# A change to a kernel

A Trainium2 kernel in Tile. Each change is traced through the code before it is run; then its result is given, and at the end why.

## The kernel

This version passes the check below.

~~~python
import itertools
from contextlib import ExitStack
import concourse.bass as bass
import concourse.tile as tile
from concourse import mybir
from concourse._compat import with_exitstack
from concourse.masks import make_identity
FP = mybir.dt.float32
BF = mybir.dt.bfloat16
I32 = mybir.dt.int32
AF = mybir.ActivationFunctionType
OP = mybir.AluOpType
AX = mybir.AxisListType
PSUM = bass.MemoryType.PSUM
P = 128
D = 256
KC = D // P
QB = 4
QW = QB * P
EPS = 1e-5
ROOM = 60.0
@with_exitstack
def kernel_body(
    ctx: ExitStack,
    tc: tile.TileContext,
    x: bass.AP,
    adj: bass.AP,
    adjT: bass.AP,
    w0: bass.AP,
    a0: bass.AP,
    wq1: bass.AP,
    bq1: bass.AP,
    wk1: bass.AP,
    bk1: bass.AP,
    wv1: bass.AP,
    bv1: bass.AP,
    w2: bass.AP,
    a2: bass.AP,
    wq3T: bass.AP,
    wk3T: bass.AP,
    out: bass.AP,
):
    nc = tc.nc
    N = x.shape[0]
    NT = N // P
    NB = N // QW
    def pool(stack, name, bufs, **kw):
        return stack.enter_context(tc.tile_pool(name=name, bufs=bufs, reuse_waits="tile", **kw))
    const = ctx.enter_context(tc.tile_pool(name="const", bufs=1))
    feat = ctx.enter_context(tc.tile_pool(name="feat", bufs=1))
    fin = ctx.enter_context(tc.tile_pool(name="fin", bufs=2))
    fin1 = ctx.enter_context(tc.tile_pool(name="fin1", bufs=1))
    ident = const.tile([P, P], FP, name="ident")
    make_identity(nc, ident)
    ones = const.tile([P, P], FP, name="ones")
    nc.vector.memset(ones, 1.0)
    nc.scalar.preload_act_table_set("natural_log_exp_and_others")
    X = feat.tile([P, NT, D + 1], FP, name="X")
    nc.vector.memset(X[:, :, D:], 1.0)
    xv = x.rearrange("(t p) d -> p t d", p=P)
    def load_x(b, n=QB):
        for k in range(b * QB, (b + 1) * QB, n):
            nc.sync.dma_start(X[:, k:k + n, :D], xv[:, k:k + n, :])
    def load_w(sb, w, eng):
        eng.dma_start(sb, w.rearrange("(c p) f -> p c f", p=P))
    def spread(pl, ap, dims, shape, name, eng):
        sb = pl.tile(shape, FP, name=name)
        eng.dma_start(sb, bass.AP(tensor=ap.tensor, offset=ap.offset, ap=[[0, P]] + dims))
        return sb
    def attach(pl, w_sb, a_src, a_dst, H, eng):
        d = D // H
        a_sb = [spread(pl, *vec, [P, H, d], f"a{n}", eng) for n, vec in enumerate((a_src, a_dst))]
        for n in range(2):
            for c in range(KC):
                prod = pl.tile([P, H, d], FP, name="prod")
                nc.vector.tensor_tensor(prod, w_sb[:, c, :D].rearrange("p (h d) -> p h d", h=H), a_sb[n], OP.mult)
                lo = D + n * H
                nc.vector.tensor_reduce(w_sb[:, c, lo:lo + H], prod, AX.X, OP.add)
    def transposed_block(sb, bank, b, copies=(nc.vector.tensor_copy, nc.scalar.copy)):
        xT = sb.tile([P, KC, QW], FP, name="xT")
        for c in range(KC):
            pt = bank()
            for k in range(QB):
                nc.tensor.transpose(pt[:, k * P:(k + 1) * P], X[:, b * QB + k, c * P:(c + 1) * P], ident)
            copies[c](xT[:, c, :], pt)
        return xT
    def one_row(mv, k, y):
        st = fin.tile([P, 6], FP, name="bn")
        nc.vector.bn_stats(st, y)
        nc.vector.bn_aggr(mv[:, k, :], st)
    def inverse_root(v, n):
        r = fin.tile([P, n], FP, name=f"r{n}")
        nc.scalar.activation(r, v, AF.Ln)
        nc.scalar.activation(r, r, AF.Exp, scale=-0.5)
        s = fin.tile([P, n], FP, name=f"s{n}")
        nc.vector.tensor_tensor(s, r, r, OP.mult)
        nc.vector.tensor_tensor(s, s, v, OP.mult)
        nc.vector.tensor_scalar(s, s, -0.5, 1.5, OP.mult, OP.add)
        nc.vector.tensor_tensor(r, r, s, OP.mult)
        return r
    def normalise(ys, mv):
        n = len(ys)
        v = fin.tile([P, n], FP, name=f"v{n}")
        nc.vector.tensor_scalar_add(v, mv[:, :, 1], EPS)
        r = inverse_root(v, n)
        for k, y in enumerate(ys):
            nc.vector.tensor_scalar(y, y, mv[:, k, 0:1], r[:, k:k + 1], OP.subtract, OP.mult)
    def layernorm_block(b, mv):
        normalise([X[:, b * QB + k, :D] for k in range(QB)], mv)
    def additive_values(sb, bank, b, w_sb, V, src, dst, H, slope):
        g = 1.0 - slope
        xT = transposed_block(sb, bank, b)
        for k in range(QB):
            t = b * QB + k
            pw = bank()
            for c in range(KC):
                nc.tensor.matmul(pw[:, :D + 2 * H], xT[:, c, k * P:(k + 1) * P], w_sb[:, c, :],
                                 start=(c == 0), stop=(c == KC - 1))
            nc.scalar.activation(src[:, t, :], pw[:, D:D + H], AF.Exp, scale=g)
            nc.scalar.activation(dst[:, t, :], pw[:, D + H:D + 2 * H], AF.Exp, scale=g)
            nc.scalar.activation(V[:, t, D:], pw[:, D + H:D + 2 * H], AF.Exp, scale=slope)
            nc.vector.tensor_tensor(V[:, t, :D].rearrange("p (h d) -> p h d", h=H),
                                    pw[:, :D].rearrange("p (h d) -> p h d", h=H),
                                    V[:, t, D:].unsqueeze(2).to_broadcast([P, H, D // H]), OP.mult)
    def take(po, rden, H):
        o = fin.tile([P, D], FP, name="o")
        heads = "p (h d) -> p h d"
        nc.vector.tensor_tensor(o.rearrange(heads, h=H), po.rearrange(heads, h=H),
                                rden.unsqueeze(2).to_broadcast([P, H, D // H]), OP.mult)
        return o
    def add_elu(o, b, k, mv):
        y = X[:, b * QB + k, :D]
        neg = fin1.tile([P, D], FP, name="neg")
        nc.vector.tensor_scalar_min(neg, o, 0.0)
        nc.scalar.activation(neg, neg, AF.Exp)
        nc.vector.scalar_tensor_tensor(o, neg, -1.0, o, OP.add, OP.max)
        nc.vector.tensor_tensor(y, y, o, OP.add)
        one_row(mv, k, y)
    def additive_heads(a_src, a_dst, H, slope, early):
        d = D // H
        G = P // H
        HC = H // 2
        MJ = 2
        mvs, kept = {}, {}
        with ExitStack() as lay:
            keep = pool(lay, "ga_keep", 1)
            V = keep.tile([P, NT, D + H], FP, name="V")
            src = keep.tile([P, NT, H], FP, name="src")
            dst = keep.tile([P, NT, H], FP, name="dst")
            w_sb = keep.tile([P, KC, D + 2 * H], FP, name="w0_sb")
            load_x(0, 2)
            load_w(w_sb[:, :, :D], w0, nc.scalar)
            attach(keep, w_sb, a_src, a_dst, H, nc.scalar)
            load_x(1)
            rp = pool(lay, "ga_row", 2)
            zp = pool(lay, "ga_z", 8)
            sb = pool(lay, "ga_sb", 2)
            mp = pool(lay, "ga_mask", 5)
            dr = pool(lay, "ga_dram", 2, space=bass.MemoryType.DRAM)
            ps = pool(lay, "ga_ps", 2, space=PSUM)
            pa = pool(lay, "ga_pa", 2, space=PSUM)
            edges = adjT.rearrange("(t p) i -> p t i", p=P)
            row, mask, acc, prob = {}, {}, {}, {}
            def bank():
                return ps.tile([P, QW], FP, name="g")
            def first_rows():
                row[0] = rp.tile([P, H, QW], FP, name="row")
                for h in range(H):
                    pr = bank()
                    for k in range(QB):
                        nc.tensor.transpose(pr[:, k * P:(k + 1) * P], src[:, k, h:h + 1].to_broadcast([P, P]), ident)
                    (nc.scalar.copy if h % 2 else nc.vector.tensor_copy)(row[0][:, h, :], pr)
            def rows(b):
                pr = bank()
                nc.tensor.transpose(pr[:QB * H, :P], src[:, b * QB:(b + 1) * QB, :].rearrange("p k h -> p (k h)"), ident)
                line = sb.tile([QB * H, P], FP, name="line")
                nc.scalar.copy(line, pr[:QB * H, :P])
                far = dr.tile([H, QB, P], FP, name="far")
                for k in range(QB):
                    nc.sync.dma_start(far[:, k, :], line[k * H:(k + 1) * H, :])
                row[b] = rp.tile([P, H, QW], FP, name="row")
                nc.sync.dma_start(row[b].rearrange("p h i -> p (h i)"),
                                  far.rearrange("h k i -> (h k i)").unsqueeze(0).to_broadcast([P, H * QW]))
            def weights(b, j):
                m = b, j // MJ
                if j % MJ == 0:
                    mask[m] = mp.tile([P, MJ, QW], I32, name="mask")
                    nc.sync.dma_start(mask[m], edges[:, j:j + MJ, b * QW:(b + 1) * QW])
                z = prob[b, j] = zp.tile([P, H, QW], FP, name="prob")
                for h in range(H):
                    nc.scalar.activation(z[:, h, :], row[b][:, h, :], AF.Relu, bias=-1.0, scale=dst[:, j, h:h + 1])
                nc.vector.scalar_tensor_tensor(z, z, 1.0, mask[m][:, j % MJ, :].unsqueeze(1).to_broadcast([P, H, QW]),
                                               OP.add, OP.mult)
            def sums(b, js):
                if js[0] == 0:
                    acc[b] = pa.tile([P, HC + 1, QW], FP, name="acc")
                for j in js:
                    for h in range(H):
                        lo = (h % 2) * d
                        nc.tensor.matmul(acc[b][lo:lo + d, h // 2, :], V[:, j, h * d:(h + 1) * d], prob[b, j][:, h, :],
                                         start=(j == 0), stop=(j == NT - 1))
                for j in js:
                    for h in range(H):
                        nc.tensor.matmul(acc[b][h * G:(h + 1) * G, HC, :], V[:, j, D + h:D + h + 1].to_broadcast([P, G]),
                                         prob[b, j][:, h, :], start=(j == 0), stop=(j == NT - 1))
                if js[-1] == NT - 1:
                    kept[b] = fin1.tile([P, HC + 1, QW], FP, name="kept")
                    for c in range(HC + 1):
                        (nc.vector.tensor_copy if c == 1 else nc.scalar.copy)(kept[b][:, c, :], acc[b][:, c, :])
                    mvs[b] = fin.tile([P, QB, 2], FP, name="mv")
            def outputs(bank, b, k):
                po = bank().rearrange("p (c f) -> p c f", f=P)
                for c in range(HC + 1):
                    nc.tensor.transpose(po[:, c, :], kept[b][:, c, k * P:(k + 1) * P], ident)
                rden = fin.tile([P, H], FP, name="rden")
                nc.vector.reciprocal(rden, po[:, HC, ::G])
                add_elu(take(po[:, :HC, :].rearrange("p c f -> p (c f)"), rden, H), b, k, mvs[b])
                if k == QB - 1:
                    layernorm_block(b, mvs[b])
            def prepare(b):
                if b + 2 < NB:
                    load_x(b + 2)
                additive_values(sb, bank, b, w_sb, V, src, dst, H, slope)
            prepare(0)
            first_rows()
            prepare(1)
            RUN = 4
            pairs = [(b, range(j, j + RUN)) for b in range(NB) for j in range(0, NT, RUN)]
            for i in range(len(pairs) + 1):
                if i < len(pairs):
                    b, js = pairs[i]
                    for j in js:
                        weights(b, j)
                    if b == 0 and js[0] // RUN + 2 < NB:
                        prepare(js[0] // RUN + 2)
                    if js[0] == RUN and b + 1 < NB:
                        rows(b + 1)
                    if b == 1 and js[0] == 4 * RUN:
                        early()
                if i:
                    b, js = pairs[i - 1]
                    sums(b, js)
                    if b and 1 <= js[0] // RUN <= QB:
                        outputs(bank, b - 1, js[0] // RUN - 1)
        def tail(bank):
            for k in range(QB):
                outputs(bank, NB - 1, k)
        return tail
    def additive_one(w_sb, slope, tail, op, follow):
        MJ = 4
        mvs, taken = {}, {}
        with ExitStack() as lay:
            keep = pool(lay, "gb_keep", 1)
            V = keep.tile([P, NT, D + 1], FP, name="V")
            src = keep.tile([P, NT, 1], FP, name="src")
            dst = keep.tile([P, NT, 1], FP, name="dst")
            row = keep.tile([P, N], FP, name="row")
            zp = pool(lay, "gb_z", 3)
            sb = pool(lay, "gb_sb", 2)
            mp = pool(lay, "gb_mask", 3)
            pa = pool(lay, "gb_pa", 1, space=PSUM)
            ps = pool(lay, "gb_ps", 4, space=PSUM)
            edges = adjT.rearrange("(t p) i -> p t i", p=P)
            mask, acc, prob = {}, {}, {}
            def bank():
                return ps.tile([P, QW], FP, name="g")
            def prepare(b):
                additive_values(sb, bank, b, w_sb, V, src, dst, 1, slope)
                pr = bank()
                for k in range(QB):
                    nc.tensor.transpose(pr[:, k * P:(k + 1) * P], src[:, b * QB + k, :].to_broadcast([P, P]), ident)
                nc.scalar.copy(row[:, b * QW:(b + 1) * QW], pr)
            def weights(b, j):
                cols = slice(b * QW, (b + 1) * QW)
                m = b, j // MJ
                if j % MJ == 0:
                    mask[m] = mp.tile([P, MJ, QW], I32, name="mask")
                    nc.sync.dma_start(mask[m], edges[:, j:j + MJ, cols])
                e = sb.tile([P, QW], FP, name="e")
                nc.scalar.activation(e, row[:, cols], AF.Relu, bias=-1.0, scale=dst[:, j, :])
                prob[b, j] = zp.tile([P, QW], FP, name="prob")
                nc.vector.scalar_tensor_tensor(prob[b, j], e, 1.0, mask[m][:, j % MJ, :], OP.add, OP.mult)
            def sums(b, j):
                if j == 0:
                    acc[b] = [bank() if b % 2 else pa.tile([P, QW], FP, name=f"acc{k}") for k in range(QB)]
                for k in range(QB):
                    nc.tensor.matmul(acc[b][k][:, :D + 1], prob[b, j][:, k * P:(k + 1) * P], V[:, j, :],
                                     start=(j == 0), stop=(j == NT - 1))
            def take_all(b):
                for k in range(QB):
                    rden = fin.tile([P, 1], FP, name="rden1")
                    nc.vector.reciprocal(rden, acc[b][k][:, D:D + 1])
                    taken[b, k] = op.tile([P, D], FP, name="o")
                    nc.vector.tensor_scalar_mul(taken[b, k], acc[b][k][:, :D], rden)
            def outputs(b, k):
                if k == 0:
                    mvs[b] = fin.tile([P, QB, 2], FP, name="mv")
                add_elu(taken[b, k], b, k, mvs[b])
                if k == QB - 1:
                    layernorm_block(b, mvs[b])
            def even_bank():
                n = next(turn) % QB
                return pa.tile([P, QW], FP, name=f"acc{n}")
            prepare(0)
            prepare(1)
            tail(bank)
            follow.start()
            turn = itertools.count()
            units = [(b, j) for b in range(NB) for j in range(NT)]
            for i in range(len(units) + 1):
                if i < len(units):
                    b, j = units[i]
                    weights(b, j)
                    if b == 0 and j % QB == 2 and j // QB + 2 < NB:
                        prepare(j // QB + 2)
                if i:
                    b, j = units[i - 1]
                    sums(b, j)
                    if b and j % 4 == 0 and j // 4 < QB:
                        outputs(b - 1, j // 4)
                    if b == NB - 1 and j % 5 == 3:
                        follow.prepare(even_bank, j // 5)
                    if j == NT - 1:
                        take_all(b)
        def tail(bank):
            for k in range(QB):
                outputs(NB - 1, k)
        return tail
    def multi_head_attention(w_sb, b_sb, tail, rows_of_den):
        H = 4
        d = D // H
        G = P // H
        MJ = 2
        W = KC * QW
        kept, den, rden = {}, {}, {}
        with ExitStack() as lay:
            keep = pool(lay, "mh_keep", 1)
            kT = keep.tile([P, KC, N], FP, name="kT")
            qT = keep.tile([P, KC, N], FP, name="qT")
            V = keep.tile([P, NT, D], FP, name="V")
            shift = keep.tile([P, 1], FP, name="shift")
            qscale = d ** -0.5
            with ExitStack() as pro:
                wp = pool(pro, "mh_w", 1)
                sb = pool(pro, "mh_in", 3)
                ps = pool(pro, "mh_ps", 8, space=PSUM)
                big = {n: wp.tile([P, NB, KC], FP, name=f"{n}big") for n in "qk"}
                xTs = {}
                def bank():
                    return ps.tile([P, QW], FP, name="g")
                def keys(b):
                    xT = xTs[b] = transposed_block(sb, bank, b, (nc.scalar.copy, nc.scalar.copy))
                    for n, to, scale in (("k", kT, 1.0), ("q", qT, qscale)):
                        for o in range(KC):
                            pk = bank()
                            for c in range(KC):
                                nc.tensor.matmul(pk, w_sb[n][:, c, o * P:(o + 1) * P], xT[:, c, :],
                                                 start=(c == 0), stop=(c == KC - 1))
                            part = to[:, o, b * QW:(b + 1) * QW]
                            nc.scalar.activation(part, pk, AF.Identity, bias=b_sb[n][:, o:o + 1], scale=scale)
                            nc.vector.tensor_reduce(big[n][:, b, o:o + 1], part, AX.X, OP.max,
                                                    apply_absolute_value=True)
                def values(b):
                    for k in range(0, QB, 2):
                        pv = bank().rearrange("p (k f) -> p k f", f=D)
                        for s in range(2):
                            for c in range(KC):
                                nc.tensor.matmul(pv[:, s, :], xTs[b][:, c, (k + s) * P:(k + s + 1) * P], w_sb["v"][:, c, :],
                                                 start=(c == 0), stop=(c == KC - 1))
                        nc.vector.tensor_tensor(V[:, b * QB + k:b * QB + k + 2, :], pv,
                                                b_sb["v"].unsqueeze(1).to_broadcast([P, 2, D]), OP.add)
                keys(0)
                tail(bank)
                values(0)
                for b in range(1, NB - 1):
                    keys(b)
                    if b < NB - 2:
                        values(b)
                keys(NB - 1)
                top = {}
                for n in "qk":
                    top[n] = wp.tile([P, KC], FP, name=f"{n}top")
                    nc.vector.tensor_reduce(top[n], big[n].rearrange("p b o -> p o b"), AX.X, OP.max)
                nc.vector.tensor_tensor(top["q"], top["q"], top["k"], OP.mult)
                most = wp.tile([P, KC * KC], FP, name="most")
                for r in range(KC):
                    half = slice(r * d, (r + 1) * d)
                    pm = bank()
                    nc.tensor.matmul(pm[:, :KC], ones[half, :], top["q"][half, :], start=True, stop=True)
                    nc.vector.tensor_copy(most[:, r * KC:(r + 1) * KC], pm[:, :KC])
                nc.vector.tensor_reduce(shift, most, AX.X, OP.max)
                nc.vector.tensor_scalar(shift, shift, -1.0, ROOM, OP.mult, OP.add)
                nc.vector.tensor_scalar_min(shift, shift, 0.0)
                values(NB - 2)
                values(NB - 1)
            zp = pool(lay, "mh_z", 7)
            mp = pool(lay, "mh_mask", 3)
            ps = pool(lay, "mh_pz", 3, space=PSUM)
            pa = pool(lay, "mh_pa", 1, space=PSUM)
            edges = adj.rearrange("(t p) i -> p t i", p=P)
            mask, acc, prob = {}, {}, {}
            dp = rows_of_den()
            def weights(b, j, c):
                cols = slice(b * QW, (b + 1) * QW)
                m = b, j // MJ
                if c == 0 and j % MJ == 0:
                    mask[m] = mp.tile([P, MJ, QW], I32, name="mask")
                    nc.sync.dma_start(mask[m], edges[:, j:j + MJ, cols])
                if c == 0 and j == 0:
                    den[b] = dp.tile([P, 3, W], FP, name="den")
                p = ps.tile([P, KC, QW], FP, name="p")
                for r in range(KC):
                    half = slice(r * d, (r + 1) * d)
                    nc.tensor.matmul(p[:, r, :], kT[half, c, j * P:(j + 1) * P], qT[half, c, cols],
                                     start=True, stop=True)
                nc.scalar.activation(p, p, AF.Exp, bias=shift)
                z = prob[b, j, c] = zp.tile([P, KC, QW], FP, name="prob")
                flat = z.rearrange("p r i -> p (r i)")
                nc.vector.tensor_tensor(z, p, mask[m][:, j % MJ, :].unsqueeze(1).to_broadcast([P, KC, QW]),
                                        OP.mult)
                if c == 0:
                    to = den[b][:, 0, :]
                    if j == 0:
                        nc.gpsimd.tensor_copy(to, flat)
                    else:
                        nc.gpsimd.tensor_tensor(to, to, flat, OP.add)
                else:
                    to = den[b][:, 1 + j % 2, :]
                    if j < 2:
                        nc.sync.dma_start(to, flat)
                    else:
                        nc.gpsimd.dma_start(to, flat, accum_op=OP.add)
            def sums(b, j, c):
                if c == 0 and j == 0:
                    acc[b] = pa.tile([P, KC, QW], FP, name="acc")
                for r in range(KC):
                    h = KC * c + r
                    nc.tensor.matmul(acc[b][r * d:(r + 1) * d, c, :], V[:, j, h * d:(h + 1) * d],
                                     prob[b, j, c][:, r, :], start=(j == 0), stop=(j == NT - 1))
                if j == NT - 1:
                    if c == 0:
                        kept[b] = fin1.tile([P, KC + 1, QW], FP, name="kept")
                    nc.scalar.copy(kept[b][:, c, :], acc[b][:, c, :])
            def row_sums(bank, b):
                s = kept[b]
                pd = bank()
                for h in range(H):
                    cols = slice((h % KC) * QW, (h % KC + 1) * QW)
                    parts = [den[b][:, n, cols] for n in ((0,) if h < KC else (1, 2))]
                    for n, part in enumerate(parts):
                        nc.tensor.matmul(pd[h * G:(h + 1) * G, :], ones[:, :G], part,
                                         start=(n == 0), stop=(n == len(parts) - 1))
                nc.scalar.copy(s[:, KC, :], pd)
            def reciprocals(bank, b):
                s = kept[b]
                pd = bank()
                for k in range(QB):
                    nc.tensor.transpose(pd[:, k * P:(k + 1) * P], s[:, KC, k * P:(k + 1) * P], ident)
                rden[b] = fin.tile([P, QB, H], FP, name="rden4")
                nc.vector.reciprocal(rden[b].rearrange("p k h -> p (k h)"), pd[:, ::G])
            def half(bank, b, k):
                po = bank().rearrange("p (k f) -> p k f", f=D)
                for i in range(2):
                    for c in range(KC):
                        nc.tensor.transpose(po[:, i, c * P:(c + 1) * P],
                                            kept[b][:, c, (k + i) * P:(k + i + 1) * P], ident)
                o = fin1.tile([P, 2, D], FP, name="oh")
                nc.vector.tensor_tensor(o.rearrange("p k (h d) -> p (k h) d", h=H),
                                        po.rearrange("p k (h d) -> p (k h) d", h=H),
                                        rden[b][:, k:k + 2, :].rearrange("p k h -> p (k h)").unsqueeze(2)
                                        .to_broadcast([P, 2 * H, d]), OP.mult)
                y = X[:, b * QB + k:b * QB + k + 2, :D]
                nc.vector.tensor_tensor(y, y, o, OP.add)
            def close(b):
                mv = fin.tile([P, QB, 2], FP, name="mv")
                for k in range(QB):
                    one_row(mv, k, X[:, b * QB + k, :D])
                layernorm_block(b, mv)
            def halves():
                p = ps.tile([P, KC, QW], FP, name="p")
                left = [p[:, r, :] for r in range(KC)]
                return lambda: left.pop(0)
            def finish(b, j):
                if j == 4:
                    row_sums(halves(), b)
                elif j == 6:
                    bank = halves()
                    reciprocals(bank, b)
                    half(bank, b, 0)
                elif j == 8:
                    half(halves(), b, 2)
                elif j == 10:
                    close(b)
            units = [(b, j + s, c) for b in range(NB) for j in range(0, NT, 2) for c in range(KC) for s in range(2)]
            RUN = 3
            groups = [units[i:i + RUN] for i in range(0, len(units), RUN)]
            with tc.manual_schedule(engines={mybir.EngineType.PE}):
                for i in range(len(groups) + 1):
                    if i < len(groups):
                        for u in groups[i]:
                            weights(*u)
                    if i:
                        for u in groups[i - 1]:
                            sums(*u)
                        for b, j, c in groups[i - 1]:
                            if b and c and not j % 2:
                                finish(b - 1, j)
        def tail(bank):
            b = NB - 1
            row_sums(bank, b)
            reciprocals(bank, b)
            half(bank, b, 0)
            half(bank, b, 2)
            close(b)
        return tail
    class Cosine:
        def __init__(self, stack):
            self.stack = stack
        def start(self):
            keep = self.stack.enter_context(tc.tile_pool(name="co_keep", bufs=1, side="right", reuse_waits="tile"))
            self.pool = self.stack.enter_context(tc.tile_pool(name="co_in", bufs=2, side="right", reuse_waits="tile"))
            self.T = keep.tile([P, 2, N], FP, name="T")
            self.w_sb = keep.tile([P, KC, 2 * P], FP, name="w3_sb")
            load_w(self.w_sb[:, :, :P], wq3T, nc.sync)
            load_w(self.w_sb[:, :, P:], wk3T, nc.sync)
        def prepare(self, bank, b):
            in_, w_sb, T = self.pool, self.w_sb, self.T
            xT = transposed_block(in_, bank, b)
            norm = in_.tile([P, QB, 2], FP, name="norm")
            rows = in_.tile([P, QB, 2, P], FP, name="rows")
            for k in range(QB):
                t = k % 2
                if t == 0:
                    pr = bank().rearrange("p (t n f) -> p t n f", t=2, f=P)
                for c in range(KC):
                    nc.tensor.matmul(pr[:, t, :, :], xT[:, c, k * P:(k + 1) * P], w_sb[:, c, :],
                                     start=(c == 0), stop=(c == KC - 1))
                for n in range(2):
                    sq = in_.tile([P, P], FP, name="sq")
                    nc.scalar.activation(sq, pr[:, t, n, :], AF.Square, accum_out=norm[:, k, n:n + 1])
                if t:
                    nc.vector.tensor_copy(rows[:, k - 1:k + 1], pr)
            v = in_.tile([P, QB * 2], FP, name="v")
            nc.vector.tensor_scalar_max(v, norm.rearrange("p k n -> p (k n)"), 1e-8)
            r = inverse_root(v, QB * 2)
            flat = rows.rearrange("p k n f -> p (k n) f")
            nc.vector.tensor_tensor(flat, flat, r.unsqueeze(2).to_broadcast([P, QB * 2, P]), OP.mult)
            for n in range(2):
                pt = bank()
                for k in range(QB):
                    nc.tensor.transpose(pt[:, k * P:(k + 1) * P], rows[:, k, n, :], ident)
                nc.scalar.copy(T[:, n, b * QW:(b + 1) * QW], pt)
    def cosine_attention(co, tail):
        MJ = 8
        T, in_ = co.T, co.pool
        with ExitStack() as lay:
            sb = pool(lay, "co_sb", 3)
            pz = pool(lay, "co_pz", 2, space=PSUM)
            ps = pool(lay, "co_ps", 2, space=PSUM)
            pa = pool(lay, "co_pa", 1, space=PSUM)
            edges = adjT.rearrange("(t p) i -> p t i", p=P)
            ov = out.rearrange("(t p) d -> p t d", p=P)
            mask, acc, prob = {}, {}, {}
            def bank():
                return ps.tile([P, QW], FP, name="g")
            def weights(b, j):
                cols = slice(b * QW, (b + 1) * QW)
                if j % MJ == 0:
                    mask[b, j // MJ] = sb.tile([P, MJ, QW], BF, name="mask")
                    nc.gpsimd.dma_start(mask[b, j // MJ], edges[:, j:j + MJ, cols])
                p = bank() if b and j % 2 else pz.tile([P, QW], FP, name="p")
                nc.tensor.matmul(p, T[:, 0, j * P:(j + 1) * P], T[:, 1, cols], start=True, stop=True)
                z = prob[b, j] = sb.tile([P, QW], FP, name="prob")
                nc.scalar.activation(z, p, AF.Exp)
                nc.vector.tensor_tensor(z, z, mask[b, j // MJ][:, j % MJ, :], OP.mult)
            def sums(b, j):
                if j == 0:
                    acc[b] = [pa.tile([P, D + 1], FP, name=f"acc{k}") for k in range(QB)]
                for k in range(QB):
                    nc.tensor.matmul(acc[b][k], prob[b, j][:, k * P:(k + 1) * P], X[:, j, :],
                                     start=(j == 0), stop=(j == NT - 1))
            def outputs(b, n):
                y = in_.tile([P, QB, D], FP, name="y")
                for k0 in range(0, QB, n):
                    mv = fin.tile([P, n, 2], FP, name=f"mv{n}")
                    for k in range(k0, k0 + n):
                        t = b * QB + k
                        rden = fin.tile([P, 1], FP, name="rden1")
                        nc.vector.reciprocal(rden, acc[b][k][:, D:])
                        nc.vector.tensor_scalar(y[:, k, :], acc[b][k][:, :D], rden, 0.5, OP.mult, OP.mult)
                        nc.vector.scalar_tensor_tensor(y[:, k, :], X[:, t, :D], 1.5, y[:, k, :], OP.mult, OP.add)
                        one_row(mv, k - k0, y[:, k, :])
                    normalise([y[:, k, :] for k in range(k0, k0 + n)], mv)
                    nc.sync.dma_start(ov[:, b * QB + k0:b * QB + k0 + n, :], y[:, k0:k0 + n, :])
            units = [(b, j) for b in range(NB) for j in range(NT)]
            LAG = 2
            for i in range(len(units) + LAG):
                if i < len(units):
                    b, j = units[i]
                    weights(b, j)
                    if (b, j) == (0, 1):
                        tail(bank)
                        co.prepare(bank, NB - 2)
                    elif (b, j) == (0, 12):
                        co.prepare(bank, NB - 1)
                if i >= LAG:
                    b, j = units[i - LAG]
                    sums(b, j)
                    if j == NT - 1:
                        outputs(b, QB if b < NB - 1 else 2)
    w2_sb = const.tile([P, KC, D + 2], FP, name="w2_sb")
    wm_sb, bm_sb = {}, {}
    with ExitStack() as weights1, ExitStack() as den1, ExitStack() as weights3:
        wp = weights1.enter_context(tc.tile_pool(name="w1", bufs=1, side="right"))
        def early():
            for n, w in (("q", wq1), ("k", wk1), ("v", wv1)):
                wm_sb[n] = wp.tile([P, KC, D], FP, name=f"w{n}_sb")
                load_w(wm_sb[n], w, nc.sync)
            for n, bias in (("q", bq1), ("k", bk1)):
                bm_sb[n] = wp.tile([P, KC], FP, name=f"b{n}_sb")
                nc.sync.dma_start(bm_sb[n], bias)
            nc.vector.tensor_scalar_mul(bm_sb["q"], bm_sb["q"], (D // 4) ** -0.5)
            bm_sb["v"] = spread(wp, bv1, [[1, D]], [P, D], "bv_sb", nc.sync)
            load_w(w2_sb[:, :, :D], w2, nc.sync)
            attach(wp, w2_sb, (a2, [[D, 1], [1, D]]), (a2[D:], [[D, 1], [1, D]]), 1, nc.sync)
        def rows_of_den():
            weights1.close()
            return den1.enter_context(tc.tile_pool(name="mh_den", bufs=2, side="right", reuse_waits="tile"))
        d0 = a0.shape[1] // 2
        src0 = [[2 * d0, 4], [1, d0]]
        tail = additive_heads((a0, src0), (a0[:, d0:], src0), 4, 0.2, early)
        tail = multi_head_attention(wm_sb, bm_sb, tail, rows_of_den)
        def last(bank):
            tail(bank)
            den1.close()
        op = weights3.enter_context(tc.tile_pool(name="gb_o", bufs=QB))
        co = Cosine(weights3)
        tail2 = additive_one(w2_sb, 0.01, last, op, co)
        cosine_attention(co, tail2)
def kernel(**inputs):
    import numpy as np
    import concourse.bacc as bacc
    from concourse.bass_utils import run_bass_kernel_spmd
    given = {name: np.asarray(a) for name, a in inputs.items()}
    arrays = {
        "x": given["x"],
        "adj": given["adj"],
        "adjT": given["adj"].T,
        "w0": given["L0_gnn_W"],
        "a0": given["L0_gnn_a"],
        "wq1": given["L1_gnn_Wq"],
        "bq1": given["L1_gnn_bq"].reshape(KC, P).T,
        "wk1": given["L1_gnn_Wk"],
        "bk1": given["L1_gnn_bk"].reshape(KC, P).T,
        "wv1": given["L1_gnn_Wv"],
        "bv1": given["L1_gnn_bv"],
        "w2": given["L2_gnn_W"],
        "a2": given["L2_gnn_a"].reshape(2 * D),
        "wq3T": given["L3_gnn_Wq"].T,
        "wk3T": given["L3_gnn_Wk"].T,
    }
    arrays = {f"in_{name}": np.ascontiguousarray(a) for name, a in arrays.items()}
    nc = bacc.Bacc("TRN2", target_bir_lowering=False, num_devices=1)
    args = [nc.dram_tensor(name, a.shape, mybir.dt.from_np(a.dtype), kind="ExternalInput").ap()
            for name, a in arrays.items()]
    out = nc.dram_tensor("out", arrays["in_x"].shape, FP, kind="ExternalOutput").ap()
    with tile.TileContext(nc) as tc:
        kernel_body(tc, *args, out)
    return run_bass_kernel_spmd(nc, [arrays], core_ids=[0]).results[0]["out"]
~~~

## The check

Each version is built for the chip and then run in the instruction-level simulator with its race detector on. The run must end, and the outputs must be finite and agree with the reference within bounds. A version can fail by a data race, a semaphore race, a deadlock, NaN or inf, wrong values, a read of memory that it has not written, or a refusal by the build. The simulator fills memory that was never written with NaN and refuses most reads of bytes that still belong to an earlier tile. Tile gives a tile its slot at its first write; tiles of one tag take their slots in the order in which the code first writes them, while other ready work may be reordered; a deadlock over slots is found when the kernel is built.

## Change 1, to the kernel above

~~~diff
--- before.py
+++ after.py
@@ -8,6 +8,7 @@
 FP = mybir.dt.float32
 BF = mybir.dt.bfloat16
 I32 = mybir.dt.int32
+U8 = mybir.dt.uint8
 AF = mybir.ActivationFunctionType
 OP = mybir.AluOpType
 AX = mybir.AxisListType
@@ -136,7 +137,7 @@
         nc.vector.scalar_tensor_tensor(o, neg, -1.0, o, OP.add, OP.max)
         nc.vector.tensor_tensor(y, y, o, OP.add)
         one_row(mv, k, y)
-    def additive_heads(a_src, a_dst, H, slope, early):
+    def additive_heads(a_src, a_dst, H, slope, early, narrow):
         d = D // H
         G = P // H
         HC = H // 2
@@ -237,6 +238,8 @@
                         rows(b + 1)
                     if b == 1 and js[0] == 4 * RUN:
                         early()
+                    if b and i % 2:
+                        narrow()
                 if i:
                     b, js = pairs[i - 1]
                     sums(b, js)
@@ -326,18 +329,19 @@
             for k in range(QB):
                 outputs(NB - 1, k)
         return tail
-    def multi_head_attention(w_sb, b_sb, tail, rows_of_den):
+    def multi_head_attention(w_sb, b_sb, tail, rows_of_den, narrow_edges):
         H = 4
         d = D // H
         G = P // H
-        MJ = 2
+        MJ = 4
+        NH = N // d
         W = KC * QW
         kept, den, rden = {}, {}, {}
         with ExitStack() as lay:
             keep = pool(lay, "mh_keep", 1)
             kT = keep.tile([P, KC, N], FP, name="kT")
             qT = keep.tile([P, KC, N], FP, name="qT")
-            V = keep.tile([P, NT, D], FP, name="V")
+            V = keep.tile([P, NH, P], FP, name="V")
             shift = keep.tile([P, 1], FP, name="shift")
             qscale = d ** -0.5
             with ExitStack() as pro:
@@ -361,14 +365,17 @@
                             nc.vector.tensor_reduce(big[n][:, b, o:o + 1], part, AX.X, OP.max,
                                                     apply_absolute_value=True)
                 def values(b):
-                    for k in range(0, QB, 2):
-                        pv = bank().rearrange("p (k f) -> p k f", f=D)
-                        for s in range(2):
+                    n = QW // d
+                    for k in range(0, n, QB):
+                        pv = bank().rearrange("p (k f) -> p k f", f=P)
+                        for s in range(QB):
                             for c in range(KC):
-                                nc.tensor.matmul(pv[:, s, :], xTs[b][:, c, (k + s) * P:(k + s + 1) * P], w_sb["v"][:, c, :],
-                                                 start=(c == 0), stop=(c == KC - 1))
-                        nc.vector.tensor_tensor(V[:, b * QB + k:b * QB + k + 2, :], pv,
-                                                b_sb["v"].unsqueeze(1).to_broadcast([P, 2, D]), OP.add)
+                                for r in range(KC):
+                                    nc.tensor.matmul(pv[r * d:(r + 1) * d, s, :], xTs[b][:, c, (k + s) * d:(k + s + 1) * d],
+                                                     w_sb["v"][:, c, r * P:(r + 1) * P],
+                                                     start=(c == 0), stop=(c == KC - 1))
+                        nc.vector.tensor_tensor(V[:, b * n + k:b * n + k + QB, :], pv,
+                                                b_sb["v"].unsqueeze(1).to_broadcast([P, QB, P]), OP.add)
                 keys(0)
                 tail(bank)
                 values(0)
@@ -393,63 +400,66 @@
                 nc.vector.tensor_scalar_min(shift, shift, 0.0)
                 values(NB - 2)
                 values(NB - 1)
-            zp = pool(lay, "mh_z", 7)
+            zp = pool(lay, "mh_z", 8)
             mp = pool(lay, "mh_mask", 3)
             ps = pool(lay, "mh_pz", 3, space=PSUM)
             pa = pool(lay, "mh_pa", 1, space=PSUM)
-            edges = adj.rearrange("(t p) i -> p t i", p=P)
             mask, acc, prob = {}, {}, {}
             dp = rows_of_den()
-            def weights(b, j, c):
+            def weights(b, j):
                 cols = slice(b * QW, (b + 1) * QW)
                 m = b, j // MJ
-                if c == 0 and j % MJ == 0:
-                    mask[m] = mp.tile([P, MJ, QW], I32, name="mask")
-                    nc.sync.dma_start(mask[m], edges[:, j:j + MJ, cols])
-                if c == 0 and j == 0:
+                if j % MJ == 0:
+                    mask[m] = mp.tile([P, MJ, QW], U8, name="mask")
+                    for c in range(KC):
+                        nc.sync.dma_start(mask[m][c * d:(c + 1) * d], narrow_edges(b, j, MJ))
+                if j == 0:
                     den[b] = dp.tile([P, 3, W], FP, name="den")
                 p = ps.tile([P, KC, QW], FP, name="p")
-                for r in range(KC):
-                    half = slice(r * d, (r + 1) * d)
-                    nc.tensor.matmul(p[:, r, :], kT[half, c, j * P:(j + 1) * P], qT[half, c, cols],
-                                     start=True, stop=True)
+                for c in range(KC):
+                    for r in range(KC):
+                        half = slice(r * d, (r + 1) * d)
+                        nc.tensor.matmul(p[c * d:(c + 1) * d, r, :], kT[half, c, j * d:(j + 1) * d], qT[half, c, cols],
+                                         start=True, stop=True)
                 nc.scalar.activation(p, p, AF.Exp, bias=shift)
-                z = prob[b, j, c] = zp.tile([P, KC, QW], FP, name="prob")
+                z = prob[b, j] = zp.tile([P, KC, QW], FP, name="prob")
                 flat = z.rearrange("p r i -> p (r i)")
                 nc.vector.tensor_tensor(z, p, mask[m][:, j % MJ, :].unsqueeze(1).to_broadcast([P, KC, QW]),
                                         OP.mult)
-                if c == 0:
+                if j % 2 == 0:
                     to = den[b][:, 0, :]
                     if j == 0:
                         nc.gpsimd.tensor_copy(to, flat)
                     else:
                         nc.gpsimd.tensor_tensor(to, to, flat, OP.add)
                 else:
-                    to = den[b][:, 1 + j % 2, :]
-                    if j < 2:
+                    to = den[b][:, 1 + j // 2 % 2, :]
+                    if j < 4:
                         nc.sync.dma_start(to, flat)
                     else:
                         nc.gpsimd.dma_start(to, flat, accum_op=OP.add)
-            def sums(b, j, c):
-                if c == 0 and j == 0:
+            def sums(b, j):
+                if j == 0:
                     acc[b] = pa.tile([P, KC, QW], FP, name="acc")
                 for r in range(KC):
-                    h = KC * c + r
-                    nc.tensor.matmul(acc[b][r * d:(r + 1) * d, c, :], V[:, j, h * d:(h + 1) * d],
-                                     prob[b, j, c][:, r, :], start=(j == 0), stop=(j == NT - 1))
-                if j == NT - 1:
-                    if c == 0:
-                        kept[b] = fin1.tile([P, KC + 1, QW], FP, name="kept")
-                    nc.scalar.copy(kept[b][:, c, :], acc[b][:, c, :])
+                    for c in range(KC):
+                        half = slice(c * d, (c + 1) * d)
+                        nc.tensor.matmul(acc[b][r * d:(r + 1) * d, c, :], V[half, j, r * d:(r + 1) * d],
+                                         prob[b, j][half, r, :], start=(j == 0), stop=(j == NH - 1))
+                if j == NH - 1:
+                    kept[b] = fin1.tile([P, KC + 1, QW], FP, name="kept")
+                    nc.scalar.copy(kept[b][:, 0, :], acc[b][:, 0, :])
+                    nc.vector.tensor_copy(kept[b][:, 1, :], acc[b][:, 1, :])
             def row_sums(bank, b):
                 s = kept[b]
                 pd = bank()
-                for h in range(H):
-                    cols = slice((h % KC) * QW, (h % KC + 1) * QW)
-                    parts = [den[b][:, n, cols] for n in ((0,) if h < KC else (1, 2))]
-                    for n, part in enumerate(parts):
-                        nc.tensor.matmul(pd[h * G:(h + 1) * G, :], ones[:, :G], part,
-                                         start=(n == 0), stop=(n == len(parts) - 1))
+                for n in range(3):
+                    for r in range(KC):
+                        for c in range(KC):
+                            h = KC * c + r
+                            half = slice(c * d, (c + 1) * d)
+                            nc.tensor.matmul(pd[h * G:(h + 1) * G, :], ones[half, :G],
+                                             den[b][half, n, r * QW:(r + 1) * QW], start=(n == 0), stop=(n == 2))
                 nc.scalar.copy(s[:, KC, :], pd)
             def reciprocals(bank, b):
                 s = kept[b]
@@ -481,30 +491,27 @@
                 left = [p[:, r, :] for r in range(KC)]
                 return lambda: left.pop(0)
             def finish(b, j):
-                if j == 4:
+                if j == 6:
                     row_sums(halves(), b)
-                elif j == 6:
+                elif j == 10:
                     bank = halves()
                     reciprocals(bank, b)
                     half(bank, b, 0)
-                elif j == 8:
+                elif j == 14:
                     half(halves(), b, 2)
-                elif j == 10:
+                elif j == 18:
                     close(b)
-            units = [(b, j + s, c) for b in range(NB) for j in range(0, NT, 2) for c in range(KC) for s in range(2)]
-            RUN = 3
-            groups = [units[i:i + RUN] for i in range(0, len(units), RUN)]
+            LAG = 3
+            units = [(b, j) for b in range(NB) for j in range(NH)]
             with tc.manual_schedule(engines={mybir.EngineType.PE}):
-                for i in range(len(groups) + 1):
-                    if i < len(groups):
-                        for u in groups[i]:
-                            weights(*u)
-                    if i:
-                        for u in groups[i - 1]:
-                            sums(*u)
-                        for b, j, c in groups[i - 1]:
-                            if b and c and not j % 2:
-                                finish(b - 1, j)
+                for i in range(len(units) + LAG):
+                    if i < len(units):
+                        weights(*units[i])
+                    if i >= LAG:
+                        b, j = units[i - LAG]
+                        sums(b, j)
+                        if b:
+                            finish(b - 1, j)
         def tail(bank):
             b = NB - 1
             row_sums(bank, b)
@@ -608,6 +615,17 @@
                     sums(b, j)
                     if j == NT - 1:
                         outputs(b, QB if b < NB - 1 else 2)
+    NJ = 16
+    slim = ctx.enter_context(tc.tile_pool(name="slim", bufs=1, space=bass.MemoryType.DRAM))
+    slim_edges = {}
+    todo = iter([(b, j) for b in range(NB) for j in range(0, 2 * NT, NJ)])
+    def narrow():
+        for b, j in itertools.islice(todo, 2):
+            slim_edges[b, j] = slim.tile([P // 2, NJ, QW], U8, name=f"edges{b}_{j}")
+            nc.gpsimd.dma_start(slim_edges[b, j],
+                                adj.rearrange("(t p) i -> p t i", p=P // 2)[:, j:j + NJ, b * QW:(b + 1) * QW])
+    def narrow_edges(b, j, n):
+        return slim_edges[b, j - j % NJ][:, j % NJ:j % NJ + n, :]
     w2_sb = const.tile([P, KC, D + 2], FP, name="w2_sb")
     wm_sb, bm_sb = {}, {}
     with ExitStack() as weights1, ExitStack() as den1, ExitStack() as weights3:
@@ -620,7 +638,11 @@
                 bm_sb[n] = wp.tile([P, KC], FP, name=f"b{n}_sb")
                 nc.sync.dma_start(bm_sb[n], bias)
             nc.vector.tensor_scalar_mul(bm_sb["q"], bm_sb["q"], (D // 4) ** -0.5)
-            bm_sb["v"] = spread(wp, bv1, [[1, D]], [P, D], "bv_sb", nc.sync)
+            bm_sb["v"] = wp.tile([P, P], FP, name="bv_sb")
+            for c in range(KC):
+                half = slice(c * P // KC, (c + 1) * P // KC)
+                nc.sync.dma_start(bm_sb["v"][half, :], bass.AP(tensor=bv1.tensor, offset=bv1.offset + c * P,
+                                                               ap=[[0, P // KC], [1, P]]))
             load_w(w2_sb[:, :, :D], w2, nc.sync)
             attach(wp, w2_sb, (a2, [[D, 1], [1, D]]), (a2[D:], [[D, 1], [1, D]]), 1, nc.sync)
         def rows_of_den():
@@ -628,8 +650,8 @@
             return den1.enter_context(tc.tile_pool(name="mh_den", bufs=2, side="right", reuse_waits="tile"))
         d0 = a0.shape[1] // 2
         src0 = [[2 * d0, 4], [1, d0]]
-        tail = additive_heads((a0, src0), (a0[:, d0:], src0), 4, 0.2, early)
-        tail = multi_head_attention(wm_sb, bm_sb, tail, rows_of_den)
+        tail = additive_heads((a0, src0), (a0[:, d0:], src0), 4, 0.2, early, narrow)
+        tail = multi_head_attention(wm_sb, bm_sb, tail, rows_of_den, narrow_edges)
         def last(bank):
             tail(bank)
             den1.close()
~~~

### Trace

1. Hunks in order.
- `U8` is added.
- `additive_heads` calls `narrow()` when `b and i % 2`.
- `multi_head_attention`: `MJ = 4`, `NH = N // d`, `V` becomes `[P, NH, P]`.
- `values`: 64-key tiles, PSUM `pv` split by partition halves, new bias layout.
- `mh_z` gets 8 slots; `weights(b, j)` uses a U8 `mask`, four score matmuls into `p`, new `den` indices.
- `sums`: four matmuls into `acc`, `stop` at `NH - 1`, two copies into `kept`.
- `row_sums`: twelve matmuls into one `pd`.
- `finish` points 6, 10, 14, 18; units `(b, j)` with `LAG = 3`.
- DRAM pool `slim`, `narrow`, `narrow_edges`.
- `bm_sb["v"]` becomes `[P, P]`, two DMAs; the calls are updated.

2. Size. N is not printed. The unchanged `follow.prepare(even_bank, j // 5)` runs for `j % 5 == 3`, and `cosine_attention` prepares `NB - 2` and `NB - 1` itself. With NT = 32, j = 3, 8, ..., 28 gives blocks 0 to 5, and NB = 8 adds 6 and 7. With NT = 16, block 2 would be prepared before its output exists. So N = 4096, NT = 32, NB = 8, NH = 64, d = 64, G = 32.

3. Does `narrow` cover every key that `narrow_edges` asks for? `todo` has 8 × 4 = 32 items (j = 0, 16, 32, 48). `pairs` has 64 entries; b ≥ 1 for i = 8..63, with 28 odd values, each taking 2 items. After 16 calls the list is spent and `islice` yields nothing. `b` is the one just set from `pairs[i]`. For j = 60: key `(b, 48)`, slice 12:16 of 16. All keys exist before layer 1 is traced. The int32 to uint8 cast is on `nc.gpsimd.dma_start`, which is where the Trainium skill, "DMA: Bandwidth & Descriptors", puts casting DMAs. Each has 64 × 16 runs of 512 elements. The mask load is uint8 to uint8 on `nc.sync`, no cast. `mask[p, jj, i]` = adj[(j+jj)·64 + p, b·512 + i] on both halves, the orientation of the old `edges`.

4. `values`. n = 8, k = 0, 4; `pv` is `[P, 4, 128]`, one bank. For s = 0: (c0, r0) `start` on partitions 0-63, (c0, r1) `start` on 64-127, then c1 accumulates on each. A `start` clears bits only on the quadrants written, so r1 leaves r0's group intact. s = 1 starts after s = 0 closed, and clearing bits keeps data. All operands start at partition 0 with K = 128, one row tile. `V[r·64 + q, j, f]` = value feature r·128 + f of key j·64 + q. The bias rows `half` c hold `bv1[c·P : c·P + P]`, matching r. Last write b = 7, k = 4: 60:64 of 64. Size per partition is 64 × 128 × 4 = 32 KiB, as before.

5. Scores in `weights`. `p` is two banks, bank r. Operands `kT[half r, c, ...]` and `qT[half r, c, cols]` start at partition r·64, so the row tile is r; the output is partitions c·64. Bank 0 only gets row tile 0, bank 1 only row tile 64, with two column tiles on disjoint quadrants. Head is features c·128 + r·64, h = 2c + r. `z[c·64 + q, r, i]` is head 2c + r, key q. The uint8 `mask` is converted on read by VectorE, one PSUM input only. No shared bank across row tiles here.

6. `sums`. `V[half c, j, r·64:(r+1)·64]` is feature c·128 + r·64, head 2c + r; `prob[half c, r, :]` is the same head. Output `acc[r·64.., c, :]`: bank c receives only row tile c·64. At j = 0 the two `start` writes in a bank lie on quadrants 0-1 and 2-3. The layout of `kept[:, c, :]` equals the old one. ScalarE reads bank 0 and VectorE bank 1, different banks.

7. `den`. j = 0 copies into slot 0, even j add. j = 1: `1 + 0 % 2` = 1, plain DMA; j = 3: `1 + 1 % 2` = 2, plain DMA; j = 5 → 1, j = 7 → 2, j = 63 → 2, accumulating. Each slot is written before it is added to, and all 64 tiles are counted. Tile orders these by the `den[b]` tile.

8. `row_sums`. `pd = bank()` is `p[:, 0, :]` from `halves()`, or one `g` tile in `tail`: one bank of `[128, 512]` fp32. The loop for n = 0:
- r0, c0: h = 0, operands at partition 0, output partitions 0-31.
- r0, c1: h = 2, operands `ones[64:128, :G]` and `den[b][64:128, ...]`, output 64-95.
- r1, c0: h = 1, row tile 0, output 32-63.
- r1, c1: h = 3, row tile 64, output 96-127.
n = 1 and 2 repeat. The arithmetic is right: each head owns a quadrant, and `start` at n = 0 clears that quadrant alone. The old code used `ones[:, :G]` on all 128 partitions, a single row tile.

9. Is the bank shared by two row tiles at once? Consecutive matmuls alternate between row tile 0 and row tile 64 and all write the bank of `pd`. The Trainium skill, "PSUM — Partial Sum Buffer", quotes AWS that different column tiles may share a bank on disjoint partitions, but different row tiles may not access one bank at the same time, and software must synchronise them. The Trainium skill, "TensorE: Matmul & The Clock Gate", reports that matmuls of different row groups run concurrently, starting about 4 ns apart. Between two TensorE instructions that write one tile Tile gives queue order only, and no line places a wait or another engine's access between h = 0 and h = 2. The point on the other side: the measured collision is for one bank × quadrant, and here the quadrants differ (row tile 0 writes 0 and 1, row tile 64 writes 2 and 3). The rule as quoted for row tiles is by bank, without that exception. The passing code keeps to it: the `most` loop takes `pm = bank()` per half, and the scores use `p[:, r, :]`. This is an unordered pair of writes into one bank, first met at `finish(0, 6)`.

10. Slots and order. `prob`: LAG 3 keeps 4 live of 8. `mask`: each lives 4 units, 3 slots. `den[b-1]` is read at j = 6 of b, long before `den[b+1]` needs its slot. `kept` (1 slot) of b-1 is last read at j = 14, before `kept[b]` at j = 63. `acc[b]` waits on the two copies, which depend on earlier matmuls and on the last uses of the previous `kept`. `halves()` takes a `p` slot whose earlier holder is freed by VectorE in `weights`. PSUM stays 3 × 2 + 2 = 8 banks. No cycle forms.

11. Space. `mh_z` grows 4096 B; `mask` falls from 4096 B to 2048 B a slot, 6144 B less; `bv_sb` halves. The total shrinks.

12. Weighing. Values, indices, initial writes, slots and space close. The one open fault is in `row_sums`: two row tiles writing one PSUM bank back to back with queue order only. It is present on every schedule, and nothing earlier fails. The doubt is whether the conflict is judged per bank or per quadrant; a per-quadrant judgement would let the version pass, and a builder check could refuse it earlier. The forecast is a PSUM bank conflict, reported as a data race.

Verdict before the run: it fails with a data race (chance of passing: 42 in 100).

### Result

The version passed the check. It also gave the right result on a Trainium2 chip.

## Why change 1 passed

A near version failed with a data race:

~~~text
PsumBankConflict: PSUM bank conflict (core 0): PE WRITE(acc_5633) and the earlier PE WRITE(acc_5633) both use PSUM bank 6, partitions 0-31, and nothing orders them: the earlier instruction is PE instruction #2506 and engine PE is only synchronized with PE instructions through #2497. PSUM collision: two Tensor Engine matmuls from different row tiles (stationary operands at SBUF partitions 0 and 64, tiling mode 64x64) write the same PSUM bank quadrant (partitions 0-63 and 0-63) without ordering. The PE array runs different row tiles of one tiling mode concurrently; on trn2 this is NRT error 1004 (PSUM_COLLISION) at 4 or more fp32 columns per matmul and silently wrong sums at 1-2 columns.
[cut]
~~~

From that version to this one (the hunks that bear on the fault; 6 others are left out):

~~~diff
--- before.py
+++ after.py
@@ -364,12 +366,15 @@
                                                     apply_absolute_value=True)
                 def values(b):
-                    for k in range(0, QB, 2):
-                        pv = bank().rearrange("p (k f) -> p k f", f=D)
-                        for s in range(2):
+                    n = QW // d
+                    for k in range(0, n, QB):
+                        pv = bank().rearrange("p (k f) -> p k f", f=P)
+                        for s in range(QB):
                             for c in range(KC):
-                                nc.tensor.matmul(pv[:, s, :], xTs[b][:, c, (k + s) * P:(k + s + 1) * P], w_sb["v"][:, c, :],
-                                                 start=(c == 0), stop=(c == KC - 1))
-                        nc.vector.tensor_tensor(V[:, b * QB + k:b * QB + k + 2, :], pv,
-                                                b_sb["v"].unsqueeze(1).to_broadcast([P, 2, D]), OP.add)
+                                for r in range(KC):
+                                    nc.tensor.matmul(pv[r * d:(r + 1) * d, s, :], xTs[b][:, c, (k + s) * d:(k + s + 1) * d],
+                                                     w_sb["v"][:, c, r * P:(r + 1) * P],
+                                                     start=(c == 0), stop=(c == KC - 1))
+                        nc.vector.tensor_tensor(V[:, b * n + k:b * n + k + QB, :], pv,
+                                                b_sb["v"].unsqueeze(1).to_broadcast([P, QB, P]), OP.add)
                 keys(0)
                 tail(bank)
@@ -397,29 +402,30 @@
                 values(NB - 1)
             zp = pool(lay, "mh_z", 8)
-            mp = pool(lay, "mh_mask", 4)
+            mp = pool(lay, "mh_mask", 3)
             ps = pool(lay, "mh_pz", 3, space=PSUM)
             pa = pool(lay, "mh_pa", 1, space=PSUM)
             mask, acc, prob = {}, {}, {}
             dp = rows_of_den()
-            def weights(b, j, c):
+            def weights(b, j):
                 cols = slice(b * QW, (b + 1) * QW)
                 m = b, j // MJ
-                if c == 0 and j % MJ == 0:
-                    mask[m] = mp.tile([P, MJ, QW], BF, name="mask")
-                    nc.sync.dma_start(mask[m], narrow_edges(b, j, MJ))
-                if c == 0 and j == 0:
+                if j % MJ == 0:
+                    mask[m] = mp.tile([P, MJ, QW], U8, name="mask")
+                    for c in range(KC):
+                        nc.sync.dma_start(mask[m][c * d:(c + 1) * d], narrow_edges(b, j, MJ))
+                if j == 0:
                     den[b] = dp.tile([P, 3, W], FP, name="den")
                 p = ps.tile([P, KC, QW], FP, name="p")
-                for t in range(2):
+                for c in range(KC):
                     for r in range(KC):
                         half = slice(r * d, (r + 1) * d)
-                        nc.tensor.matmul(p[t * d:(t + 1) * d, r, :], kT[half, c, j * P + t * d:j * P + (t + 1) * d],
-                                         qT[half, c, cols], start=True, stop=True)
+                        nc.tensor.matmul(p[c * d:(c + 1) * d, r, :], kT[half, c, j * d:(j + 1) * d], qT[half, c, cols],
+                                         start=True, stop=True)
                 nc.scalar.activation(p, p, AF.Exp, bias=shift)
-                z = prob[b, j, c] = zp.tile([P, KC, QW], FP, name="prob")
+                z = prob[b, j] = zp.tile([P, KC, QW], FP, name="prob")
                 flat = z.rearrange("p r i -> p (r i)")
                 nc.vector.tensor_tensor(z, p, mask[m][:, j % MJ, :].unsqueeze(1).to_broadcast([P, KC, QW]),
                                         OP.mult)
-                if c == 0:
+                if j % 2 == 0:
                     to = den[b][:, 0, :]
                     if j == 0:
@@ -428,31 +434,18 @@
                         nc.gpsimd.tensor_tensor(to, to, flat, OP.add)
                 else:
-                    to = den[b][:, 1 + j % 2, :]
-                    if j < 2:
+                    to = den[b][:, 1 + j // 2 % 2, :]
+                    if j < 4:
                         nc.sync.dma_start(to, flat)
                     else:
                         nc.gpsimd.dma_start(to, flat, accum_op=OP.add)
-            def sums(b, j, turn):
-                if j == 0 and turn == 0:
+            def sums(b, j):
+                if j == 0:
                     acc[b] = pa.tile([P, KC, QW], FP, name="acc")
                 for r in range(KC):
                     for c in range(KC):
-                        t = c ^ turn
-                        h = KC * c + r
-                        half = slice(t * d, (t + 1) * d)
-                        nc.tensor.matmul(acc[b][r * d:(r + 1) * d, c, :], V[half, j, h * d:(h + 1) * d],
-                                         prob[b, j, c][half, r, :], start=(j == 0 and turn == 0),
-                                         stop=(j == NT - 1 and turn == 1))
-                if turn == 1:
-                    keep_sums(b, j)
-            def whole_sums(b, j):
-                for c in range(KC):
-                    for r in range(KC):
-                        h = KC * c + r
-                        nc.tensor.matmul(acc[b][r * d:(r + 1) * d, c, :], V[:, j, h * d:(h + 1) * d],
-                                         prob[b, j, c][:, r, :], start=False, stop=(j == NT - 1))
-                keep_sums(b, j)
-            def keep_sums(b, j):
-                if j == NT - 1:
+                        half = slice(c * d, (c + 1) * d)
+                        nc.tensor.matmul(acc[b][r * d:(r + 1) * d, c, :], V[half, j, r * d:(r + 1) * d],
+                                         prob[b, j][half, r, :], start=(j == 0), stop=(j == NH - 1))
+                if j == NH - 1:
                     kept[b] = fin1.tile([P, KC + 1, QW], FP, name="kept")
                     nc.scalar.copy(kept[b][:, 0, :], acc[b][:, 0, :])
@@ -461,10 +454,11 @@
                 s = kept[b]
                 pd = bank()
-                for h in range(H):
-                    cols = slice((h % KC) * QW, (h % KC + 1) * QW)
-                    parts = [den[b][:, n, cols] for n in ((0,) if h < KC else (1, 2))]
-                    for n, part in enumerate(parts):
-                        nc.tensor.matmul(pd[h * G:(h + 1) * G, :], ones[:, :G], part,
-                                         start=(n == 0), stop=(n == len(parts) - 1))
+                for n in range(3):
+                    for r in range(KC):
+                        for c in range(KC):
+                            h = KC * c + r
+                            half = slice(c * d, (c + 1) * d)
+                            nc.tensor.matmul(pd[h * G:(h + 1) * G, :], ones[half, :G],
+                                             den[b][half, n, r * QW:(r + 1) * QW], start=(n == 0), stop=(n == 2))
                 nc.scalar.copy(s[:, KC, :], pd)
             def reciprocals(bank, b):
@@ -499,27 +492,23 @@
                 return lambda: left.pop(0)
             def finish(b, j):
-                if j == 4:
+                if j == 6:
                     row_sums(halves(), b)
-                elif j == 6:
+                elif j == 10:
                     bank = halves()
                     reciprocals(bank, b)
                     half(bank, b, 0)
-                elif j == 8:
+                elif j == 14:
                     half(halves(), b, 2)
-                elif j == 10:
+                elif j == 18:
                     close(b)
-            LAG = 2
-            units = [(b, j) for b in range(NB) for j in range(NT)]
+            LAG = 3
+            units = [(b, j) for b in range(NB) for j in range(NH)]
             with tc.manual_schedule(engines={mybir.EngineType.PE}):
                 for i in range(len(units) + LAG):
-                    for turn in range(2):
-                        if i < len(units):
-                            if i >= LAG:
-                                sums(*units[i - LAG], turn)
-                            weights(*units[i], turn)
-                        elif turn:
-                            whole_sums(*units[i - LAG])
+                    if i < len(units):
+                        weights(*units[i])
                     if i >= LAG:
                         b, j = units[i - LAG]
+                        sums(b, j)
                         if b:
                             finish(b - 1, j)
~~~

The exposure is 64-row operand tiles sharing PSUM banks. The deciding rule is the message's: matmuls from different row tiles of one tiling mode may not write "the same PSUM bank quadrant" unordered. The PSUM page cited in step 9 measures the collision per bank × quadrant too, but its AWS quotation forbids the whole bank. The message reports a shared quadrant, which breaks both forms; this version's pass shows that the check does not apply the bank-wide form.

In `sums`, `half = slice(c * d, (c + 1) * d)` and the output `acc[b][r * d:(r + 1) * d, c, :]` use the same `c`, so each bank sees one row tile. The near version had `t = c ^ turn`: `acc[b][0:64, c, :]` took one row tile at turn 0 and the other at turn 1, with no wait written between them. That matches "SBUF partitions 0 and 64" and "partitions 0-63 and 0-63" on `acc_5633`; in the printed code only those `sums` matmuls write an `acc` tile from 64-row operands, so #2506 is one of them. The new `values` and `weights` make the repair possible by putting head pair `c` on partition half `c`.

`row_sums` does put two row tiles in one bank. `h = KC * c + r` keeps them apart: `c = 0` writes partitions 0-63 and `c = 1` writes 64-127, for every `n`. The chip run gave the right result; no run of other tile shapes is shown.

The trace in hindsight. Step 9 went wrong: "The rule as quoted for row tiles is by bank, without that exception." That sentence reports the quotation correctly; the error was to assume that the bank-wide quotation decides, although the same step noted that the measured collision is per bank × quadrant. Step 8 already held the answer: h = 0, 1 (row tile 0) on quadrants 0 and 1, h = 2, 3 (row tile 64) on quadrants 2 and 3. No quadrant gets two row tiles, so step 12's "open fault" was none. Step 6 closed the real risk correctly.

Step 2 has a false reason: "With NT = 16, block 2 would be prepared before its output exists." Its outputs end at j = 12 and `follow.prepare` would reach it at j = 13. NT = 16 is excluded instead by `js[0] == 4 * RUN`, which would never call `early()`. N = 4096 remains likely, not printed.

To carry over. When a change splits matmul operands into partition halves, list for every PSUM bank and 32-partition quadrant which row tiles write it over the whole loop. An unordered pair from different row tiles of one tiling mode on one quadrant is the collision; disjoint quadrants of one bank passed here.
